# Residual graph layers: GAT with MLP, two graph convolutions, pairwise attention

A Trainium2 kernel in raw Bass, and a series of changes to it. Each change is traced through the code, then its result is given.

The kernel carries B items of 512 nodes by 128 features through a chain of graph layers, with the nodes held as T = 4 chunks of 128 partitions. `pool`, `act`, `dve` and `pe` each walk their own list in `ORDER`, and `AHEAD` says how many items each step runs ahead, so one pass works on up to five items at different depths. `run` issues LAST = 4 opening passes with only the items that exist, then a `Fori` loop, then closing passes that skip items past the end. Matmuls and transposes land in the shared PSUM buffers `bank[...]`, and most results are split into fp16 high and low halves for the next product. Order between engines comes only from semaphores: `since` waits for a count of `per * q + k`, and each `then_inc` on a computing instruction adds one.

## The inputs

The reference program's inputs, by name, type and shape:

~~~text
x: float32 [16, 512, 128]
adj: float32 [512, 512]
L0_gnn_Wp: float32 [128, 128]
L0_gnn_bp: float32 [128]
L0_gnn_a_src: float32 [128]
L0_gnn_a_dst: float32 [128]
L0_gnn_gat_g: float32 [128]
L0_gnn_gat_b: float32 [128]
L0_gnn_eps: float32 [1]
L0_gnn_W1: float32 [128, 128]
L0_gnn_b1: float32 [128]
L0_gnn_mlp_g: float32 [128]
L0_gnn_mlp_b: float32 [128]
L0_gnn_W2: float32 [128, 128]
L0_gnn_b2: float32 [128]
L1_gnn_W: float32 [2, 128, 128]
L1_gnn_e: float32 [1, 128]
L1_gnn_bias: float32 [128]
L2_gnn_weight: float32 [3, 1, 128, 128]
L2_gnn_bias: float32 [1, 1, 128]
L3_gnn_others_weight: float32 [128, 128]
L3_gnn_self_weight: float32 [128, 128]
L3_gnn_att_weight: float32 [256, 1]
~~~

## The kernel

This version passes the check below. Parts that the changes do not touch are left out, as marked.

~~~python
from contextlib import ExitStack
import concourse.bass as bass
from concourse import mybir
P = 128
ALU = mybir.AluOpType
ACT = mybir.ActivationFunctionType
F32 = mybir.dt.float32
F16 = mybir.dt.float16
AX_X = mybir.AxisListType.X
FLOAT_MIN = -3.4028234663852886e38
NEG_BIG = -9.0e15
LN_EPS = 1e-5
WS = 64.0
def build(nc, x, adj, Wp, bp, a_src, a_dst, gat_g, gat_b, eps, W1, b1, mlp_g, mlp_b, W2, b2,
          L1_W, L1_e, L1_bias, L2_weight, L2_bias, L3_others, L3_self, L3_att, out):
    B, N, D = x.shape
    T = N // P
    H = N // 2
    TH = T // 2
    assert D == P and N == 512 and L1_e.shape[1] == P
    WP, WZ, WO2, L1A, L1B, L2A, L2B, L2C, L3O, L3S = range(10)
    (R_BP, R_ASRC, R_ADST, R_GG, R_GB, R_B1, R_MG, R_MB, R_B2, R_L1, R_L2, R_A1, R_A2) = range(13)
    with ExitStack() as ctx:
        def sb(name, shape, dt=F32):
            return ctx.enter_context(nc.sbuf_tensor(name, shape, dt))
        def ps(name, shape=(P, 512), dt=F32):
            return ctx.enter_context(nc.psum_tensor(name, list(shape), dt))
# ... lines 28 to 58 left out
        def area(at, per_part, inner):
            return work[:, at:at + per_part * inner].rearrange("p (a b) -> p a b", b=inner)
# ... lines 61 to 63 left out
        rest = 3 * T * P + 2 * T * H
        p_lv = area(rest, 2, H)
        p_h, p_g2hl = (work[:, rest + k * T * P:rest + (k + 1) * T * P].bitcast(F16)
                       .rearrange("p (h t d) -> p h t d", h=2, t=T) for k in (1, 2))
        p_hT = work[:, rest + 3 * T * P:rest + 4 * T * P].bitcast(F16).rearrange("p (h n) -> p h n", h=2)
        assert rest + 4 * T * P <= 3 * T * N
        tri = sb("tri", [P, P])
        kcol = sb("kcol", [P, 1])
        krow = sb("krow", [P, P])
        small = sb("small", [P, 16, T])
        pick_t = sb("pick_t", [P, T, P], F16)
        q16 = sb("q16", [P, T, N], F16)
        norms = {"s": 1, "g": 1, "f": 1, "m": 2, "p": 1}
        stats = {k: sb(f"{k}_stats", [P, T, 6]) for k in norms}
        mv = {k: sb(f"{k}_mv", [P, T, 2]) for k in norms}
        rstd = {k: sb(f"{k}_rstd", [P, 4, T]) for k in norms}
        y = {k: sb(f"{k}_y", [P, T, P]) for k in norms}
        s_fT = sb("s_fT", [P, 2, N], F16)
        s_h1 = sb("s_h1", [P, T, P])
        s_s = sb("s_s", [P, 6, T])
        s_t = sb("s_t", [P, T, N])
        s_e = sb("s_e", [P, T, N])
        g_s = sb("g_s", [P, 2, T])
        g_pt = sb("g_pt", [P, T, N])
        g_y2 = sb("g_y2", [P, T, P])
        g_hg = sb("g_hg", [P, T, P])
        g_hghl = sb("g_hghl", [P, 2, T, P], F16)
        g_fT = sb("g_fT", [P, 2, N], F16)
# ... lines 92 to 99 left out
        def halves(b):
            return b[:, :].bitcast(F16).rearrange("p (h n) -> p h n", h=2)
# ... lines 102 to 115 left out
        S = {n: ctx.enter_context(nc.semaphore(n)) for n in names}
        block = ctx.enter_context(nc.Block())
        def flat(ap):
            return ap.rearrange("p t d -> p (t d)")
        def row4(r):
            return rows[:, r:r + 1, :].broadcast_to([P, T, P])
        def node_view(dram):
            return dram.rearrange("(t p) d -> p t d", p=P)
        def since(eng, sem, q, per, k):
            if isinstance(q, int) and per * q + k <= 0:
                return
            eng.wait_ge(sem, per * q + k)
        def since_apart(eng, sem, q, per, k):
            since(eng, sem, q, per, k)
            if not isinstance(q, int):
                eng.sem_inc(S["waits_passed"], 1)
        def normed(eng, stage, what, q, k):
            since(eng, S[f"{stage}_{what}"], q, norms[stage], k + 1)
        AHEAD = {n: k for k, names_ in (
            (4, "x_stats x_apply x_turn x_low score_rows score_src project scores negmax exp"),
            (3, "weigh weigh2 heads heads_stats heads_apply"),
            (2, "gat_out gat_low gin gin_low mlp_in mlp_stats mlp_apply mlp_turn mlp_low mlp_out"),
            (1, "l2_stats l2_apply l2_high l2_low off off_low own own_low l2_out l3_stats l3_apply l3_high l3_low "
                "lap lap_low cheb cheb_low l3_turn l3_out l3_add"),
            (0, "l4_stats l4_apply l4_high l4_low l4_turn pair_rows pair_lrelu pair_feats pair_cols pair_mask pair_max "
                "pair_exp pair_sums pair_scale late_high late_low l4_out")) for n in names_.split()}
        ORDER = {
            "pool": """x_stats l4_stats l2_stats heads_stats scores gat_out gat_low l3_stats mlp_stats late_high
                  mlp_low late_low l3_add""".split(),
            "act": """x_turn l4_high l2_high project scores l4_turn off own pair_rows gat_out gin pair_cols l3_high
                  pair_exp lap cheb late_high l3_turn exp l3_out mlp_turn""".split(),
            "dve": """x_stats l4_stats l2_stats weigh x_apply l4_apply l2_apply weigh2 x_low score_src l4_low l2_low
                  heads_stats scores heads_apply off_low own_low pair_lrelu l2_out gin_low l3_stats pair_mask
                  l3_apply pair_max mlp_stats mlp_apply l3_low lap_low cheb_low pair_sums pair_scale negmax l4_out
                  mlp_out""".split(),
            "pe": """weigh weigh2 x_turn score_rows heads project l4_turn off own pair_rows pair_feats l2_out gin
                  pair_cols mlp_in lap cheb l3_turn l3_out mlp_turn l4_out mlp_out""".split(),
        }
        LAST = 4
        GAP = AHEAD["x_turn"] - AHEAD["gin"]
        def run(eng, order, step, prepare):
            for i in range(-LAST, 0):
                for k in range(4):
                    prepare(4 * (i + LAST) + k) if i < 2 - LAST and k < 1 else None
                for name in order:
                    if i + AHEAD[name] >= 0:
                        step(name, i + AHEAD[name])
                for k in range(1, 4):
                    prepare(4 * (i + LAST) + k) if i < 2 - LAST else None
            with eng.Fori(0, B - LAST) as i:
                for name in order:
                    step(name, i + AHEAD[name])
            for i in range(B - LAST, B):
                for name in order:
                    if i + AHEAD[name] < B:
# ... lines 171 to 186 left out
        def _(pool):
            def bcast(v):
                return v.rearrange("(o d) -> o d", o=1).broadcast_to([P, v.shape[0]])
# ... lines 190 to 194 left out
            pool.dma_start(e_col[:], L1_e.rearrange("o k -> k o")).then_inc(S["rows_loaded"], 16)
            pool.dma_start(mlp_col[:, 0:1], mlp_g.rearrange("(d o) -> d o", o=1)).then_inc(S["rows_loaded"], 16)
            pool.dma_start(mlp_col[:, 1:2], mlp_b.rearrange("(d o) -> d o", o=1)).then_inc(S["rows_loaded"], 16)
            pool.dma_start(e_last[:], L1_e[0:1, P - 1:P].broadcast_to([P, 1])).then_inc(S["rows_loaded"], 16)
            pool.dma_start(eps1[:], eps.rearrange("(o d) -> o d", o=1).broadcast_to([P, 1])).then_inc(
                S["rows_loaded"], 16)
            n = 0
            def link(ins):
                nonlocal n
                n += 1
                ins.then_inc(S["pool_chain"], 1)
                pool.wait_ge(S["pool_chain"], n)
# ... lines 207 to 215 left out
            pool.iota(krow[:], pattern=[[1, P]], base=0, channel_multiplier=0,
                      allow_small_or_imprecise_dtypes=True)
            pool.tensor_copy(ident16[:], ident[:]).then_inc(S["consts"], 1)
            def root(q, stage, k, eps_=LN_EPS):
                normed(pool, stage, "mv", q, k)
                if not isinstance(q, int):
                    pool.sem_inc(S["waits_passed"], 1)
                pool.tensor_scalar(rstd[stage][:, 0], mv[stage][:, :, 1], eps_, None, ALU.add).then_inc(
                    S[f"{stage}_var"], 1)
                normed(pool, stage, "var", q, k)
                pool.tensor_tensor(rstd[stage][:, 1], rstd[stage][:, 0], mhalf[:], ALU.pow).then_inc(
                    S[f"{stage}_rstd"], 1)
            def step(name, q):
                if name == "x_stats":
                    root(q, "s", 0)
                elif name == "scores":
                    for t in range(T):
                        since(pool, S["s_relu"], q, T, t + 1)
                        pool.tensor_tensor(s_e[:, t], s_e[:, t], s_t[:, t], ALU.add).then_inc(S["s_lrelu"], 1)
                elif name == "heads_stats":
                    since(pool, S["g_recip"], q, 1, 1)
                    pool.tensor_tensor(g_s[:, 1], g_s[:, 0], g_s[:, 0], ALU.mult).then_inc(S["g_recip2"], 1)
                    since(pool, S["g_recip2"], q, 1, 1)
                    normed(pool, "g", "mv", q, 0)
                    pool.tensor_tensor(rstd["g"][:, 2], mv["g"][:, :, 1], g_s[:, 1], ALU.mult).then_inc(S["g_v1"], 1)
                    since_apart(pool, S["g_v1"], q, 1, 1)
                    pool.tensor_scalar(rstd["g"][:, 0], rstd["g"][:, 2], LN_EPS, None, ALU.add).then_inc(
                        S["g_var"], 1)
                    normed(pool, "g", "var", q, 0)
                    pool.tensor_tensor(rstd["g"][:, 3], rstd["g"][:, 0], mhalf[:], ALU.pow).then_inc(S["g_v2"], 1)
                    since(pool, S["g_v2"], q, 1, 1)
                    pool.tensor_tensor(rstd["g"][:, 1], rstd["g"][:, 3], g_s[:, 0], ALU.mult).then_inc(
                        S["g_rstd"], 1)
                elif name == "gat_out":
                    normed(pool, "g", "y", q, 0)
                    pool.tensor_tensor(g_y2[:], y["g"][:], row4(R_GG), ALU.mult).then_inc(S["g_gain"], 1)
                    since(pool, S["g_gain"], q, 1, 1)
                    pool.tensor_tensor(g_y2[:], g_y2[:], row4(R_GB), ALU.add).then_inc(S["g_shift"], 1)
                elif name == "gat_low":
                    since(pool, S["g_hghi"], q, 1, 1)
                    pool.tensor_tensor(g_hghl[:, 1], g_hg[:], g_hghl[:, 0], ALU.subtract).then_inc(S["g_hglo"], 1)
                elif name == "mlp_stats":
                    root(q, "f", 0, LN_EPS * WS * WS)
                elif name == "mlp_low":
                    since(pool, S["g_zhi"], q, 1, 1)
                    pool.tensor_tensor(g_fT[:, 1], flat(g_z[:]), g_fT[:, 0], ALU.subtract).then_inc(S["g_zlo"], 1)
                elif name == "l2_stats":
                    root(q, "m", 0)
                elif name == "l3_stats":
                    root(q, "m", 1)
                elif name == "l3_add":
                    since_apart(pool, S["m_relu"], q, 1, 1)
                    pool.tensor_tensor(x_all[:, q], m_t, x_all[:, q], ALU.add).then_inc(S["x3_done"], 1)
                elif name == "l4_stats":
                    root(q, "p", 0)
                elif name == "late_high":
                    since(pool, S["p_gs"], q, 1, 1)
                    pool.tensor_tensor(p_g2, p_g, p_s[:, 5].unsqueeze(2).broadcast_to([P, T, P]),
                                       ALU.mult).then_inc(S["p_g2"], 1)
                elif name == "late_low":
                    since(pool, S["p_g2hi"], q, 1, 1)
                    pool.tensor_tensor(p_g2hl[:, 1], p_g2, p_g2hl[:, 0], ALU.subtract).then_inc(S["p_g2lo"], 1)
            run(pool, ORDER["pool"], step, lambda i: None)
        @block.scalar
        def _(act):
            act.wait_ge(S["w_loaded"], 160)
            act.activation(w_hl[:, 0], w_raw[:], ACT.Copy, scale=WS).then_inc(S["w_hi"], 1)
            def prepare(i):
                if i == 3:
                    act.wait_ge(S["edge_max"], 1)
                    for t in range(T):
                        ins = act.activation(wk1[:, t], wk2[:, t], ACT.Exp, bias=small[:, 6, t:t + 1],
                                             accum_out=small[:, 7, t:t + 1])
                    ins.then_inc(S["edge_exp"], 1)
                if i == 5:
                    act.wait_ge(S["degrees"], 1)
                    act.activation(small[:, 1], small[:, 0], ACT.Sqrt).then_inc(S["degree_roots"], 1)
            def step(name, q):
                if name == "x_turn":
                    since(act, S["s_turned"], q, 1, 1)
                    act.activation(s_fT[:, 0], bank[0][:], ACT.Relu).then_inc(S["s_hi"], 1)
                elif name == "project":
                    since(act, S["s_proj"], q, 1, 1)
                    since(act, S["g_heads"], q, 1, 0)
                    act.activation(flat(s_h1[:]), bank[0][:], ACT.Copy, scale=1.0 / WS).then_inc(S["s_h1"], 1)
                elif name == "scores":
                    since(act, S["g_turned"], q, T, 0)
                    since(act, S["g_recip"], q, 1, 0)
                    since(act, S["s_src"], q, 1, 1)
                    for t in range(T):
                        since(act, S["s_max"], q, T, t + 1)
                        act.activation(s_e[:, t], s_t[:, t], ACT.Relu, bias=s_s[:, 0, t:t + 1],
                                       scale=4.0).then_inc(S["s_relu"], 1)
                elif name == "exp":
                    since(act, S["s_negmax"], q, 1, 1)
                    for t in range(T):
                        since(act, S["s_lrelu"], q, T, t + 1)
                        act.activation(s_e[:, t], s_e[:, t], ACT.Exp, bias=s_s[:, 4, t:t + 1],
                                       accum_out=s_s[:, 5, t:t + 1]).then_inc(S["s_exp"], 1)
                elif name == "gat_out":
                    since(act, S["g_shift"], q, 1, 1)
                    since(act, S["g_t"], q, 1, 0)
                    since(act, S["g_sum"], q, 1, 0)
                    act.activation(g_hg[:], g_y2[:], ACT.Relu).then_inc(S["g_hg"], 1)
                    act.activation(g_hghl[:, 0], g_y2[:], ACT.Relu).then_inc(S["g_hghi"], 1)
                elif name == "gin":
                    since(act, S["g_sum"], q, 1, 1)
                    act.activation(g_fT[:, 0], bank[1][:], ACT.Copy).then_inc(S["g_hi"], 1)
                elif name == "mlp_turn":
                    since(act, S["g_zturned"], q, 1, 1)
                    act.activation(flat(g_z[:]), bank[1][:], ACT.Relu, bias=mlp_col[:, 1:2],
                                   scale=mlp_col[:, 0:1]).then_inc(S["g_zr"], 1)
                    since(act, S["g_zr"], q, 1, 1)
                    act.activation(g_fT[:, 0], flat(g_z[:]), ACT.Copy).then_inc(S["g_zhi"], 1)
                elif name in ("l2_high", "l3_high"):
                    k = 0 if name == "l2_high" else 1
                    normed(act, "m", "y", q, k)
                    act.activation(m_h[:, 0], y["m"][:], ACT.Relu).then_inc(S["m_hi"], 1)
                elif name == "off":
                    since(act, S["m_off"], q, 1, 1)
                    act.activation(m_1[:, 0], bank[4][:], ACT.Copy).then_inc(S["m_off_hi"], 1)
                elif name == "own":
                    since(act, S["m_own"], q, 1, 1)
                    act.activation(m_2[:, 0], bank[5][:], ACT.Copy).then_inc(S["m_own_hi"], 1)
                elif name == "lap":
                    since(act, S["m_lap"], q, 1, 1)
                    act.activation(m_1[:, 0], bank[4][:], ACT.Copy).then_inc(S["m_lap_hi"], 1)
                elif name == "cheb":
                    since(act, S["m_cheb"], q, 1, 1)
                    act.activation(m_2[:, 0], bank[5][:], ACT.Copy).then_inc(S["m_cheb_hi"], 1)
                elif name == "l3_turn":
                    since(act, S["m_turned"], q, 1, 1)
                    act.activation(m_hT[:], halves(bank[4]), ACT.Copy).then_inc(S["m_hT"], 1)
                elif name == "l3_out":
                    since(act, S["m_mix3"], q, 1, 1)
                    act.activation(flat(m_t), bank[5][:], ACT.Relu, scale=1.0 / WS).then_inc(S["m_relu"], 1)
                elif name == "l4_high":
                    normed(act, "p", "y", q, 0)
                    act.activation(p_h[:, 0], y["p"][:], ACT.Relu).then_inc(S["p_hi"], 1)
                elif name == "l4_turn":
                    since(act, S["p_turned"], q, 1, 1)
                    act.activation(p_hT, halves(bank[6]), ACT.Copy).then_inc(S["p_hT"], 1)
                elif name == "pair_rows":
                    since(act, S["p_vec"], q, 1, 1)
                    act.activation(p_lv, pair_view, ACT.Copy, scale=0.1).then_inc(S["p_tenth"], 1)
                elif name == "pair_cols":
                    since(act, S["p_vcol"], q, 1, 1)
                    act.activation(p_lw[:], bank[7][:, 0:2], ACT.Copy, scale=0.1).then_inc(S["p_wtenth"], 1)
                elif name == "pair_exp":
                    since(act, S["p_negmax"], q, 1, 1)
# ... lines 366 to 370 left out
                elif name == "late_high":
                    since(act, S["p_g2"], q, 1, 1)
                    act.activation(p_g2hl[:, 0], p_g2, ACT.Copy).then_inc(S["p_g2hi"], 1)
            run(act, ORDER["act"], step, prepare)
        @block.vector
        def _(dve):
            n = 0
            def link(ins, named=None):
                nonlocal n
                if named:
                    ins.then_inc(S[named], 1)
                    dve.wait_ge(S[named], 1)
                else:
                    n += 1
                    ins.then_inc(S["dve_chain"], 1)
                    dve.wait_ge(S["dve_chain"], n)
# ... lines 387 to 413 left out
            for k, r in enumerate((R_BP, R_B1, R_B2, R_L1, R_L2)):
# ... lines 415 to 419 left out
                link(dve.scalar_tensor_tensor(out=b_hi, in0=b_hi, scalar=ident[:, 0:1], in1=b_lo, op0=ALU.mult,
                                              op1=ALU.add), "biases" if k == 4 else None)
            def split(o, src):
                link(dve.tensor_copy(o[:, 0], src))
                link(dve.tensor_tensor(o[:, 1], src, o[:, 0], ALU.subtract))
            def diag_block(m, t):
                return m[:, t, t * P:(t + 1) * P]
            def prepare(i):
# ... lines 428 to 512 left out
                if i == 7:
# ... lines 514 to 518 left out
                    link(dve.memset(small[:, 15], 0.0), "prepared")
            def measure(q, stage, k, src):
                for t in range(T):
                    ins = dve.bn_stats(stats[stage][:, t], src(t))
                ins.then_inc(S[f"{stage}_stats"], 1)
                since_apart(dve, S[f"{stage}_stats"], q, norms[stage], k + 1)
                for t in range(T):
                    ins = dve.bn_aggr(mv[stage][:, t], stats[stage][:, t])
                ins.then_inc(S[f"{stage}_mv"], 1)
            def apply(q, stage, k, src):
                normed(dve, stage, "rstd", q, k)
                for t in range(T):
                    ins = dve.tensor_scalar(y[stage][:, t], src(t), mv[stage][:, t, 0:1],
                                            rstd[stage][:, 1, t:t + 1], ALU.subtract, ALU.mult)
                ins.then_inc(S[f"{stage}_y"], 1)
            def low(out_, src, hi, floor=None):
                op = ALU.max if floor is not None else ALU.mult
                return dve.scalar_tensor_tensor(out=out_, in0=src, scalar=0.0 if floor is not None else 1.0,
                                                in1=hi, op0=op, op1=ALU.subtract)
            def step(name, q):
                if name == "x_stats":
                    dve.wait_ge(S["x0_loaded" if isinstance(q, int) and q == 0 else "x_loaded"], 16)
                    measure(q, "s", 0, lambda t: x_all[:, q, t])
                elif name == "x_apply":
                    apply(q, "s", 0, lambda t: x_all[:, q, t])
                elif name == "x_low":
                    since(dve, S["s_hi"], q, 1, 1)
                    low(s_fT[:, 1], bank[0][:], s_fT[:, 0], 0.0).then_inc(S["s_lo"], 1)
                elif name == "score_src":
                    since(dve, S["s_rows"], q, 1, 1)
                    dve.tensor_scalar(s_s[:, 0], bank[0][:, 0:T], score_w[:, 5:6], 0.8, ALU.add,
                                      ALU.mult).then_inc(S["s_src"], 1)
                elif name == "scores":
                    since_apart(dve, S["s_rows"], q, 1, 1)
                    for t in range(T):
                        dve.tensor_tensor_reduce(out=s_t[:, t], in0=bank[1][:], in1=gat_mask[:, t], scale=0.2,
                                                 scalar=FLOAT_MIN, op0=ALU.add, op1=ALU.max,
                                                 accum_out=s_s[:, 1, t:t + 1]).then_inc(S["s_max"], 1)
                elif name == "negmax":
                    since(dve, S["s_src"], q, 1, 1)
# ... lines 559 to 565 left out
                    dve.tensor_scalar(s_s[:, 4], s_s[:, 3], -1.0, None, ALU.mult).then_inc(S["s_negmax"], 1)
                elif name in ("weigh", "weigh2"):
                    for t in (range(TH) if name == "weigh" else range(TH, T)):
                        since(dve, S["g_turned"], q, T, t + 1)
                        dve.tensor_tensor(g_pt[:, :, t * P:(t + 1) * P],
                                          bank[2 + t % 2][:].rearrange("p (j m) -> p j m", j=T),
                                          adj_t[:, :, t * P:(t + 1) * P], ALU.mult).then_inc(S["g_weighed"], 1)
                    if name == "weigh":
                        since(dve, S["s_exp"], q, T, T)
                        dve.reciprocal(g_s[:, 0], s_s[:, 5]).then_inc(S["g_recip"], 1)
                elif name == "heads_stats":
                    since(dve, S["g_heads"], q, 1, 1)
                    measure(q, "g", 0, lambda t: bank[2][:, t * P:(t + 1) * P])
                elif name == "heads_apply":
                    since(dve, S["g_gain"], q, 1, 0)
                    apply(q, "g", 0, lambda t: bank[2][:, t * P:(t + 1) * P])
                elif name == "gin_low":
                    since(dve, S["g_hi"], q, 1, 1)
                    low(g_fT[:, 1], bank[1][:], g_fT[:, 0]).then_inc(S["g_lo"], 1)
                elif name == "mlp_stats":
                    since(dve, S["g_z"], q, 1, 1)
                    measure(q, "f", 0, lambda t: bank[0][:, t * P:(t + 1) * P])
                elif name == "mlp_apply":
                    apply(q, "f", 0, lambda t: bank[0][:, t * P:(t + 1) * P])
                elif name == "mlp_out":
                    since(dve, S["g_out"], q, 1, 1)
                    dve.scalar_tensor_tensor(out=flat(g_z[:]), in0=bank[0][:], scalar=1.0 / WS, in1=flat(g_hg[:]),
                                             op0=ALU.mult, op1=ALU.add).then_inc(S["g_t"], 1)
                    since(dve, S["g_t"], q, 1, 1)
                    dve.scalar_tensor_tensor(out=x_all[:, q], in0=g_z[:], scalar=0.0, in1=x_all[:, q],
                                             op0=ALU.max, op1=ALU.add).then_inc(S["x1_done"], 1)
                elif name in ("l2_stats", "l3_stats"):
                    k = 0 if name == "l2_stats" else 1
                    since_apart(dve, S["x1_done" if k == 0 else "x2_done"], q, 1, 1)
                    measure(q, "m", k, lambda t: x_all[:, q, t])
                elif name in ("l2_apply", "l3_apply"):
                    apply(q, "m", 0 if name == "l2_apply" else 1, lambda t: x_all[:, q, t])
                elif name in ("l2_low", "l3_low"):
                    since(dve, S["m_hi"], q, 2, 1 if name == "l2_low" else 2)
                    low(flat(m_h[:, 1]), flat(y["m"][:]), flat(m_h[:, 0]), 0.0).then_inc(S["m_lo"], 1)
                elif name == "off_low":
                    since(dve, S["m_off_hi"], q, 1, 1)
                    low(m_1[:, 1], bank[4][:], m_1[:, 0]).then_inc(S["m_off_lo"], 1)
                elif name == "own_low":
                    since(dve, S["m_own_hi"], q, 1, 1)
                    low(m_2[:, 1], bank[5][:], m_2[:, 0]).then_inc(S["m_own_lo"], 1)
                elif name == "l2_out":
                    since(dve, S["m_mix"], q, 1, 1)
# ... lines 614 to 616 left out
                elif name == "lap_low":
                    since(dve, S["m_lap_hi"], q, 1, 1)
                    low(m_1[:, 1], bank[4][:], m_1[:, 0]).then_inc(S["m_lap_lo"], 1)
                elif name == "cheb_low":
                    since(dve, S["m_cheb_hi"], q, 1, 1)
                    low(m_2[:, 1], bank[5][:], m_2[:, 0]).then_inc(S["m_cheb_lo"], 1)
                elif name == "l4_stats":
                    since_apart(dve, S["x3_done"], q, 1, 1)
# ... lines 625 to 627 left out
                elif name == "l4_low":
                    since(dve, S["p_hi"], q, 1, 1)
                    low(flat(p_h[:, 1]), flat(y["p"][:]), flat(p_h[:, 0]), 0.0).then_inc(S["p_lo"], 1)
                elif name == "pair_lrelu":
                    since(dve, S["p_tenth"], q, 1, 1)
# ... lines 633 to 674 left out
        def _(pe):
            def turn_all(banks, src, sem):
                for j in range(T):
                    for t in range(T):
                        ins = pe.transpose(banks[j][:, t * P:(t + 1) * P], src[:, t, j * P:(j + 1) * P], ident[:])
                    ins.then_inc(sem, 1)
            pe.wait_ge(S["consts"], 1)
            pe.wait_ge(S["adj_loaded"], 16)
# ... lines 683 to 719 left out
            def mm3(o, lh, ll, rh, rl, first, last):
                pe.matmul(o, lh, rh, start=first, stop=False)
                pe.matmul(o, lh, rl, start=False, stop=False)
                return pe.matmul(o, ll, rh, start=False, stop=last)
            def by_weight(b, parts, bias=None):
                if bias is not None:
                    pe.matmul(b[:], ones16[:], bias_hl[:, bias].rearrange("p t d -> p (t d)"), start=True,
                              stop=False)
                for t in range(T):
                    c = slice(t * P, (t + 1) * P)
                    for n, (f, w) in enumerate(parts):
                        last = n == len(parts) - 1 and (bias is None or t == T - 1)
                        ins = mm3(b[:, c], f[:, 0, c], f[:, 1, c], w_hl[:, 0, w], w_hl[:, 1, w],
                                  n == 0 and bias is None, last)
                return ins
            def over_nodes(b, h, m):
                for t in range(T):
                    ins = mm3(b[:], h[:, 0, t], h[:, 1, t], m[:, 0, t], m[:, 1, t], t == 0, t == T - 1)
                return ins
            def turn_parts(b, h):
                for part in range(2):
                    for t in range(T):
                        ins = pe.transpose(halves(b)[:, part, t * P:(t + 1) * P], h[:, part, t], ident16[:])
                return ins
            def passed_scores(sem, q, per):
                if not isinstance(q, int) or q + GAP < B:
                    since(pe, sem, q + GAP, per, per)
            def step(name, q):
                if name == "x_turn":
                    normed(pe, "s", "y", q, 0)
                    since(pe, S["x1_done"], q - GAP, 1, 0)
                    for t in range(T):
                        ins = pe.transpose(bank[0][:, t * P:(t + 1) * P], y["s"][:, t], ident[:])
                    ins.then_inc(S["s_turned"], 1)
                elif name == "score_rows":
                    since(pe, S["s_lo"], q, 1, 1)
                    since(pe, S["g_zr"], q - GAP, 1, 0)
                    mm3(bank[1][:], dst_hl[:, 0], dst_hl[:, 1], s_fT[:, 0], s_fT[:, 1], True, True)
                    for t in range(T):
                        c = slice(t * P, (t + 1) * P)
                        ins = mm3(bank[0][:, t:t + 1], s_fT[:, 0, c], s_fT[:, 1, c], col_hl[:, 0, 0:1],
                                  col_hl[:, 1, 0:1], True, True)
                    ins.then_inc(S["s_rows"], 1)
                elif name == "project":
                    since(pe, S["s_src"], q, 1, 1)
                    by_weight(bank[0], [(s_fT, WP)], 0).then_inc(S["s_proj"], 1)
                elif name in ("weigh", "weigh2"):
                    for t in (range(TH) if name == "weigh" else range(TH, T)):
                        since(pe, S["s_exp"], q, T, t + 1)
                        if t == 0:
                            normed(pe, "g", "y", q - 1, 0)
                        elif t == 1:
                            since(pe, S["g_weighed"], q, T, 0)
                        else:
                            since(pe, S["g_weighed"], q, T, t - 1)
                        for j in range(T):
                            ins = pe.transpose(bank[2 + t % 2][:, j * P:(j + 1) * P], s_e[:, t, j * P:(j + 1) * P],
                                               ident[:])
                        ins.then_inc(S["g_turned"], 1)
                elif name == "heads":
                    since(pe, S["g_weighed"], q, T, T)
                    since(pe, S["s_h1"], q, 1, 1)
                    for t in range(T):
                        for j in range(T):
                            ins = pe.matmul(bank[2][:, t * P:(t + 1) * P], g_pt[:, j, t * P:(t + 1) * P], s_h1[:, j],
                                            start=(j == 0), stop=(j == T - 1))
                    ins.then_inc(S["g_heads"], 1)
                elif name == "gin":
                    since(pe, S["g_hglo"], q, 1, 1)
                    passed_scores(S["s_max"], q, T)
                    over_nodes(bank[1], g_hghl, gin_t).then_inc(S["g_sum"], 1)
                elif name == "mlp_in":
                    since(pe, S["g_lo"], q, 1, 1)
                    passed_scores(S["s_h1"], q, 1)
                    by_weight(bank[0], [(g_fT, WZ)], 1).then_inc(S["g_z"], 1)
                elif name == "mlp_turn":
                    normed(pe, "f", "y", q, 0)
                    for t in range(T):
                        ins = pe.transpose(bank[1][:, t * P:(t + 1) * P], y["f"][:, t], ident[:])
                    ins.then_inc(S["g_zturned"], 1)
                elif name == "mlp_out":
                    since(pe, S["g_zlo"], q, 1, 1)
                    by_weight(bank[0], [(g_fT, WO2)], 2).then_inc(S["g_out"], 1)
                elif name == "off":
                    since(pe, S["m_lo"], q, 2, 1)
                    over_nodes(bank[4], m_h, att_t).then_inc(S["m_off"], 1)
                elif name == "own":
                    since(pe, S["m_lo"], q, 2, 1)
                    since(pe, S["m_relu"], q, 1, 0)
                    for t in range(T):
                        ins = mm3(bank[5][:, t * P:(t + 1) * P], m_h[:, 0, t], m_h[:, 1, t], att_d[:, 0, t],
                                  att_d[:, 1, t], True, True)
                    ins.then_inc(S["m_own"], 1)
                elif name == "l2_out":
                    since(pe, S["m_off_lo"], q, 1, 1)
                    since(pe, S["m_own_lo"], q, 1, 1)
                    by_weight(bank[4], [(m_2, L1A), (m_1, L1B)], 3).then_inc(S["m_mix"], 1)
                elif name == "lap":
                    since(pe, S["m_lo"], q, 2, 2)
                    over_nodes(bank[4], m_h, lap_t).then_inc(S["m_lap"], 1)
                elif name == "cheb":
                    since(pe, S["m_lo"], q, 2, 2)
                    over_nodes(bank[5], m_h, cheb_t).then_inc(S["m_cheb"], 1)
                elif name == "l3_turn":
                    since(pe, S["m_lap_lo"], q, 1, 1)
                    turn_parts(bank[4], m_h).then_inc(S["m_turned"], 1)
                elif name == "l3_out":
                    since(pe, S["m_hT"], q, 1, 1)
                    since(pe, S["m_cheb_lo"], q, 1, 1)
                    by_weight(bank[5], [(m_hT, L2A), (m_1, L2B), (m_2, L2C)], 4).then_inc(S["m_mix3"], 1)
                elif name == "l4_turn":
                    since(pe, S["p_lo"], q, 1, 1)
# ... lines 832 to 836 left out
                elif name == "pair_feats":
                    since(pe, S["p_hT"], q, 1, 1)
                    by_weight(bank[6], [(p_hT, L3O)]).then_inc(S["p_g"], 1)
                elif name == "pair_cols":
                    since(pe, S["p_lv"], q, 1, 1)
# ... lines 842 to 869 left out
_INS = ['x', 'adj', 'L0_gnn_Wp', 'L0_gnn_bp', 'L0_gnn_a_src', 'L0_gnn_a_dst', 'L0_gnn_gat_g', 'L0_gnn_gat_b',
# ... lines 871 to 873 left out
def kernel(**inputs):
# ... lines 875 to 880 left out
    for name in _INS:
        a = _np.ascontiguousarray(inputs[name])
        arrays[f"in_{name}_dram"] = a
        args.append(nc.dram_tensor(f"in_{name}_dram", a.shape, _mybir.dt.from_np(a.dtype), kind="ExternalInput").ap())
    shape = inputs["x"].shape
    args.append(nc.dram_tensor("out_dram", shape, _mybir.dt.float32, kind="ExternalOutput").ap())
# ... lines 887 to 890 left out
~~~

## The check

Each version is built for the chip and then run in the instruction-level simulator with its race detector on. The run must end, and the outputs must be finite and agree with the reference within bounds. A version can fail by a data race (a PSUM bank conflict among them), a semaphore race, a deadlock, NaN or inf, wrong values, a read of memory that it has not written, or a refusal by the build. The simulator fills memory that was never written with NaN and refuses most reads of bytes that still belong to an earlier tile.

## Change 1, to the kernel above

~~~diff
--- before.py
+++ after.py
@@ -314,8 +314,6 @@
                                        accum_out=s_s[:, 5, t:t + 1]).then_inc(S["s_exp"], 1)
                 elif name == "gat_out":
                     since(act, S["g_shift"], q, 1, 1)
-                    since(act, S["g_t"], q, 1, 0)
-                    since(act, S["g_sum"], q, 1, 0)
                     act.activation(g_hg[:], g_y2[:], ACT.Relu).then_inc(S["g_hg"], 1)
                     act.activation(g_hghl[:, 0], g_y2[:], ACT.Relu).then_inc(S["g_hghi"], 1)
                 elif name == "gin":
~~~

The change removes the waits on `g_t` and `g_sum` before `act` writes `g_hg` and `g_hghl` in `gat_out`. Two things are to be checked: whether `mlp_out` of the previous item has always read `g_hg` before `act` reaches this write, the passes without `x_turn` included, and whether `over_nodes` in `gin` of the previous item has by then read `g_hghl`.

`mlp_out` of item q-1 on `dve` reads `g_hg` in its first instruction, which raises `g_t`; the second follows a wait for that count and raises `x1_done` to q. `l2_stats` of item q-1 waits for `x1_done` of q, and `l2_apply` of q-1, later on `dve`, raises `m_y` to 2q-1. In pass q-2 `act` runs `l2_high` of item q-1 before `gat_out` of item q, and its `normed(act, "m", "y", q, k)` waits for 2q-1. That step exists for every q of at least 1, with or without `x_turn` in the pass, so the read is over before the write. Item 0 has no earlier reader.

`over_nodes` of item q-1 raises `g_sum` to q on its last matmul, and the Trainium skill, on the page "TensorE: Matmul & The Clock Gate", says that matmuls complete in program order. `act` itself waits for `g_sum` of q in `gin` of item q-1, in pass q-3. `gat_out` of item q stands behind that wait, so `g_hghl` is rewritten after its readers. `gat_low` of item q-1 on `pool`, which also reads `g_hg` and `g_hghl[:, 0]`, is over by then too, because `gin` on `pe` waits for its `g_hglo` before `over_nodes`.

Verdict: it passes the check.

Result: the version passed the check.

## Change 2, to the kernel above

~~~diff
--- before.py
+++ after.py
@@ -133,8 +133,8 @@
             since(eng, S[f"{stage}_{what}"], q, norms[stage], k + 1)
         AHEAD = {n: k for k, names_ in (
             (4, "x_stats x_apply x_turn x_low score_rows score_src project scores negmax exp"),
-            (3, "weigh weigh2 heads heads_stats heads_apply"),
-            (2, "gat_out gat_low gin gin_low mlp_in mlp_stats mlp_apply mlp_turn mlp_low mlp_out"),
+            (3, "weigh weigh2 heads heads_stats heads_apply gat_out gat_low"),
+            (2, "gin gin_low mlp_in mlp_stats mlp_apply mlp_turn mlp_low mlp_out"),
             (1, "l2_stats l2_apply l2_high l2_low off off_low own own_low l2_out l3_stats l3_apply l3_high l3_low "
                 "lap lap_low cheb cheb_low l3_turn l3_out l3_add"),
             (0, "l4_stats l4_apply l4_high l4_low l4_turn pair_rows pair_lrelu pair_feats pair_cols pair_mask pair_max "
@@ -577,7 +577,6 @@
                     since(dve, S["g_heads"], q, 1, 1)
                     measure(q, "g", 0, lambda t: bank[2][:, t * P:(t + 1) * P])
                 elif name == "heads_apply":
-                    since(dve, S["g_gain"], q, 1, 0)
                     apply(q, "g", 0, lambda t: bank[2][:, t * P:(t + 1) * P])
                 elif name == "gin_low":
                     since(dve, S["g_hi"], q, 1, 1)
~~~

The change moves `gat_out` and `gat_low` from two items ahead to three and removes the `g_gain` wait from `heads_apply`. Two things are to be checked: whether `heads_apply` rewrites `y["g"]` only after `gat_out` on `pool` has read the previous item, and whether the `g_t` count that `gat_out` on `act` waits for is reached without work queued behind it on `act`.

`heads_apply` of item q writes `y["g"]` in pass q-3, and the earlier reader, `gat_out` of item q-1 on `pool`, now sits in pass q-4. There `since(pool, S["g_gain"], q, 1, 1)` waits for `g_gain` of q, so `pool` moves on only after the read. `heads_stats` of item q comes later on `pool` and raises `g_rstd` to q+1, the count that `normed(dve, stage, "rstd", q, k)` in `apply` asks for. This place holds without the removed line.

`mlp_out` stays two items ahead. In pass -2 `act` meets `gat_out` of item 1 and waits for `g_t` of 1, raised by `mlp_out` of item 0 in the same pass. That step is behind `gin_low` of item 0 on `dve`, which waits for `g_hi` of 1. `g_hi` comes from `gin` of item 0 on `act`, queued after `gat_out`, and the Trainium skill, on the page "PSUM — Partial Sum Buffer", calls the ScalarE queue strict FIFO. Both counts stay at 0, so `act` and `dve` wait on each other for good.

Verdict: it deadlocks.

Result: the version deadlocked.

~~~text
DeadlockException: Deadlock detected!
simulate(): machine quiescent with 26 timeline(s) still parked — deadlock:
  core 0 I-1251: parked on SemWait { wait: SyncWait { sync_type: semaphore, id: 158, ant_name: Some("g_hi"), wait_mode: sem_ge_imm, wait_value: Some(1), wait_reg: None }, receive_overhead_ns: 7 }
  core 0 I-1253: parked on DeviceAcquire { device: Engine { engine: DVE, component: WAIT_STAGE }, role: OTHER, parts: DeviceParts { mask: 65535, mode: 0 } }
  core 0 I-1254: parked on DeviceAcquire { device: Engine { engine: DVE, component: WAIT_STAGE }, role: OTHER, parts: DeviceParts { mask: 65535, mode: 0 } }
  core 0 I-1255: parked on DeviceAcquire { device: Engine { engine: DVE, component: WAIT_STAGE }, role: OTHER, parts: DeviceParts { mask: 65535, mode: 0 } }
[cut]
~~~

## Change 3, to the kernel above

~~~diff
--- before.py
+++ after.py
@@ -747,7 +747,7 @@
             def step(name, q):
                 if name == "x_turn":
                     normed(pe, "s", "y", q, 0)
-                    since(pe, S["x1_done"], q - GAP, 1, 0)
+                    since(pe, S["s_h1"], q, 1, 0)
                     for t in range(T):
                         ins = pe.transpose(bank[0][:, t * P:(t + 1) * P], y["s"][:, t], ident[:])
                     ins.then_inc(S["s_turned"], 1)
~~~

The change makes `x_turn` on `pe` wait for `s_h1` of the previous item where it waited for `x1_done` at `q - GAP`. Two things are to be checked: whether `dve` has finished its `mlp_out` read of `bank[0]` before the transposes of `x_turn` overwrite it, and whether the awaited `s_h1` count is reached by work that does not depend on this `x_turn`.

`x_turn` of item q runs in pass q-4, and the `dve` read in question is `mlp_out` of item q-3, one pass earlier. Its first instruction reads `bank[0]` and raises `g_t`; its second waits for that and raises `x1_done` to q-2. In pass q-4 `l2_stats` of item q-3 waits on `dve` for `x1_done` of q-2, and `x_apply` of item q comes after it and raises `s_y` to q+1. `normed(pe, "s", "y", q, 0)` in `x_turn` asks for q+1, so the transposes follow the read. For q below 3 no earlier `mlp_out` exists.

`since(pe, S["s_h1"], q, 1, 0)` asks for q, reached by `project` of item q-1 on `act` in pass q-5. That step needs `s_proj` of q and `g_heads` of q-1, from `project` of item q-1 and `heads` of item q-2, both issued on `pe` in pass q-5. From item 3 on, `mlp_in` of item q-3 has already waited for (q-3+2)+1 = q. Item 0 skips the wait. None of these increments depends on this `x_turn`.

Verdict: it passes the check.

Result: the version passed the check.

## Change 4, on top of change 1

~~~diff
--- before.py
+++ after.py
@@ -132,24 +132,24 @@
         def normed(eng, stage, what, q, k):
             since(eng, S[f"{stage}_{what}"], q, norms[stage], k + 1)
         AHEAD = {n: k for k, names_ in (
-            (4, "x_stats x_apply x_turn x_low score_rows score_src project scores negmax exp"),
-            (3, "weigh weigh2 heads heads_stats heads_apply"),
-            (2, "gat_out gat_low gin gin_low mlp_in mlp_stats mlp_apply mlp_turn mlp_low mlp_out"),
+            (3, "x_stats x_apply x_turn x_low score_rows score_src project scores negmax exp"),
+            (2, "weigh weigh2 heads heads_stats heads_apply gat_out gat_low gin gin_low mlp_in mlp_stats mlp_apply "
+                "mlp_turn mlp_low mlp_out"),
             (1, "l2_stats l2_apply l2_high l2_low off off_low own own_low l2_out l3_stats l3_apply l3_high l3_low "
                 "lap lap_low cheb cheb_low l3_turn l3_out l3_add"),
             (0, "l4_stats l4_apply l4_high l4_low l4_turn pair_rows pair_lrelu pair_feats pair_cols pair_mask pair_max "
                 "pair_exp pair_sums pair_scale late_high late_low l4_out")) for n in names_.split()}
         ORDER = {
-            "pool": """x_stats l4_stats l2_stats heads_stats scores gat_out gat_low l3_stats mlp_stats late_high
+            "pool": """l4_stats l2_stats x_stats heads_stats gat_out gat_low l3_stats scores mlp_stats late_high
                   mlp_low late_low l3_add""".split(),
-            "act": """x_turn l4_high l2_high project scores l4_turn off own pair_rows gat_out gin pair_cols l3_high
-                  pair_exp lap cheb late_high l3_turn exp l3_out mlp_turn""".split(),
-            "dve": """x_stats l4_stats l2_stats weigh x_apply l4_apply l2_apply weigh2 x_low score_src l4_low l2_low
-                  heads_stats scores heads_apply off_low own_low pair_lrelu l2_out gin_low l3_stats pair_mask
-                  l3_apply pair_max mlp_stats mlp_apply l3_low lap_low cheb_low pair_sums pair_scale negmax l4_out
+            "act": """l4_high l2_high l4_turn off own x_turn pair_rows gat_out pair_cols project l3_high gin pair_exp
+                  lap cheb scores late_high l3_turn exp l3_out mlp_turn""".split(),
+            "dve": """l4_stats l2_stats weigh x_stats l4_apply l2_apply weigh2 x_apply l4_low l2_low heads_stats x_low
+                  heads_apply off_low own_low pair_lrelu l2_out score_src l3_stats pair_mask l3_apply pair_max
+                  l3_low gin_low lap_low cheb_low pair_sums pair_scale scores mlp_stats mlp_apply negmax l4_out
                   mlp_out""".split(),
-            "pe": """weigh weigh2 x_turn score_rows heads project l4_turn off own pair_rows pair_feats l2_out gin
-                  pair_cols mlp_in lap cheb l3_turn l3_out mlp_turn l4_out mlp_out""".split(),
+            "pe": """weigh weigh2 heads l4_turn off own x_turn pair_rows pair_feats l2_out score_rows pair_cols
+                  project gin lap cheb mlp_in l3_turn l3_out mlp_turn l4_out mlp_out""".split(),
         }
         LAST = 4
         GAP = AHEAD["x_turn"] - AHEAD["gin"]
@@ -318,10 +318,10 @@
                     act.activation(g_hghl[:, 0], g_y2[:], ACT.Relu).then_inc(S["g_hghi"], 1)
                 elif name == "gin":
                     since(act, S["g_sum"], q, 1, 1)
-                    act.activation(g_fT[:, 0], bank[1][:], ACT.Copy).then_inc(S["g_hi"], 1)
+                    act.activation(g_fT[:, 0], bank[3][:], ACT.Copy).then_inc(S["g_hi"], 1)
                 elif name == "mlp_turn":
                     since(act, S["g_zturned"], q, 1, 1)
-                    act.activation(flat(g_z[:]), bank[1][:], ACT.Relu, bias=mlp_col[:, 1:2],
+                    act.activation(flat(g_z[:]), bank[3][:], ACT.Relu, bias=mlp_col[:, 1:2],
                                    scale=mlp_col[:, 0:1]).then_inc(S["g_zr"], 1)
                     since(act, S["g_zr"], q, 1, 1)
                     act.activation(g_fT[:, 0], flat(g_z[:]), ACT.Copy).then_inc(S["g_zhi"], 1)
@@ -575,7 +575,6 @@
                     since(dve, S["g_heads"], q, 1, 1)
                     measure(q, "g", 0, lambda t: bank[2][:, t * P:(t + 1) * P])
                 elif name == "heads_apply":
-                    since(dve, S["g_gain"], q, 1, 0)
                     apply(q, "g", 0, lambda t: bank[2][:, t * P:(t + 1) * P])
                 elif name == "gin_low":
                     since(dve, S["g_hi"], q, 1, 1)
~~~

The change shortens the pipeline by one item, reorders all four engines, makes `act` read `bank[3]` in `gin` and `mlp_turn`, and drops the `g_gain` wait. Two things are to be checked: whether `bank[3]` holds what `pe` produced for `g_sum` and `g_zturned`, and whether the `s_max` count that `passed_scores` awaits in `gin` is reached without `dve` first passing `gin_low`.

`pe` keeps `over_nodes(bank[1], g_hghl, gin_t)` in `gin` and keeps transposing into `bank[1]` in `mlp_turn`. `bank[3]` holds what `weigh2` left there, the transposes of `s_e[:, 3]`. The two `act` reads are thus a fault of values, but the first of them stands behind `act`'s wait for `g_sum`.

`GAP` is now 3 - 2 = 1, and pass -2 works on item 1 for `scores` and item 0 for `gin`. `passed_scores(S["s_max"], q, T)` asks item 0 for 4 * 1 + 4 = 8. `scores` of item 0 gave 4 in pass -3; the other 4 come from `scores` of item 1 on `dve`. The new `dve` order puts `gin_low` before `scores`. `gin_low` of item 0 waits for `g_hi` of 1, `act` raises that in `gin` after `g_sum` of 1, and `pe` raises `g_sum` in the `gin` that waits for `s_max`.

The circle is closed with `s_max` at 4 and `g_sum` and `g_hi` at 0. `scores` on `act` lies behind `gin`, so `pool` starves for `s_relu` of 5. The wrong bank is never read, because the engines stop first.

Verdict: it deadlocks.

Result: the version deadlocked.

~~~text
DeadlockException: Deadlock detected!
simulate(): machine quiescent with 54 timeline(s) still parked — deadlock:
  core 0 I-1178: parked on SemWait { wait: SyncWait { sync_type: semaphore, id: 158, ant_name: Some("g_hi"), wait_mode: sem_ge_imm, wait_value: Some(1), wait_reg: None }, receive_overhead_ns: 7 }
  core 0 I-1180: parked on DeviceAcquire { device: Engine { engine: DVE, component: WAIT_STAGE }, role: OTHER, parts: DeviceParts { mask: 65535, mode: 0 } }
  core 0 I-1181: parked on DeviceAcquire { device: Engine { engine: DVE, component: WAIT_STAGE }, role: OTHER, parts: DeviceParts { mask: 65535, mode: 0 } }
  core 0 I-1182: parked on DeviceAcquire { device: Engine { engine: DVE, component: WAIT_STAGE }, role: OTHER, parts: DeviceParts { mask: 65535, mode: 0 } }
[cut]
~~~
